# A change to a kernel

A Trainium2 kernel in Tile. Each change is traced through the code before it is run; then its result is given, and at the end why.

## The inputs

From the reference program:

~~~python
kernel_name = 'mk_flamingo_gated_d1_seqx_r2_4d1db9'
~~~

The reference program's inputs, by name, type and shape:

~~~text
x: float32 [8, 512, 512]
ctx_1024: float32 [8, 512, 512]
g_xattn: float32 [1]
g_ffn: float32 [1]
L0_xattn_Wq: float32 [512, 512]
L0_xattn_bq: float32 [512]
L0_xattn_Wk: float32 [512, 512]
L0_xattn_bk: float32 [512]
L0_xattn_Wv: float32 [512, 512]
L0_xattn_bv: float32 [512]
L0_xattn_Wo: float32 [512, 512]
L0_xattn_bo: float32 [512]
L0_ffn_Wr: float32 [512, 8]
L0_ffn_br: float32 [8]
L0_ffn_W1: float32 [8, 512, 2048]
L0_ffn_b1: float32 [8, 2048]
L0_ffn_W2: float32 [8, 2048, 512]
L0_ffn_b2: float32 [8, 512]
~~~

## The kernel

This version passes the check below. Parts that the changes do not touch are left out, as marked.

~~~python
from contextlib import ExitStack
import concourse.bass as bass
import concourse.tile as tile
from concourse import mybir
from concourse.masks import make_identity
from concourse._compat import with_exitstack
F32 = mybir.dt.float32
BF16 = mybir.dt.bfloat16
I32 = mybir.dt.int32
AF = mybir.ActivationFunctionType
ALU = mybir.AluOpType
AX = mybir.AxisListType
PSUM = bass.MemoryType.PSUM
DRAM = bass.MemoryType.DRAM
P = 128
B, S, D = 8, 512, 512
NH, HD = 16, 32
QH = P // HD
DC = D // P
TT = S // P
NT = B * TT
E, HID = 8, 2048
HC = HID // P
CAP = 615
CH = 308
C2 = 2 * CH
NST = 5
COLS = [min(P, C2 - s * P) for s in range(NST)]
BL = 32
LB = [c // DC for c in COLS]
ROWS = [P, P, P, P, 112]
SPARE = NST * P
EPS = 1e-5
SCALE = 1.0 / float(HD) ** 0.5
BITS = 30
LEVEL = 3
NC = (1 << LEVEL) - 1
NONE = 1024
@with_exitstack
def gated_block(ctx: ExitStack, tc: tile.TileContext, a: dict, out: bass.AP):
    nc = tc.nc
    const = ctx.enter_context(tc.tile_pool(name="const", bufs=1))
    keep = ctx.enter_context(tc.tile_pool(name="keep", bufs=1))
    dram = ctx.enter_context(tc.tile_pool(name="dram", bufs=1, space=DRAM))
    ident = const.tile([P, P], F32, name="ident")
    make_identity(nc, ident)
    nhalf = const.tile([P, 1], F32, name="nhalf")
    nc.gpsimd.memset(nhalf, -0.5)
    def rows_of(ap, n, name):
        t = const.tile([P, n], F32, name=name)
        nc.sync.dma_start(out=t, in_=ap.partition_broadcast(P))
        return t
    logits = keep.tile([P, NT, E], F32, name="logits")
    probs_e = keep.tile([P, NT, E], F32, name="probs_e")
    gate = keep.tile([P, NT, E], F32, name="gate")
    xn_rows = dram.tile([B * S + SPARE, D + E], F32, name="xn_rows")
# ... lines 57 to 60 left out
    br_c = const.tile([P, 1], F32, name="br_c")
    wr = const.tile([P, DC, HD], F32, name="wr")
    wr_last = const.tile([P, DC, HD], F32, name="wr_last")
    for t in (br_c, wr, wr_last):
        nc.gpsimd.memset(t, 0.0)
    def iota(name, shape, pattern, base=0, per_row=0, dt=F32):
        t = const.tile(shape, dt, name=name)
        nc.gpsimd.iota(
            t, pattern, base=base, channel_multiplier=per_row, allow_small_or_imprecise_dtypes=True
        )
        return t
# ... lines 72 to 78 left out
    behind = const.tile([P, P], BF16, name="behind")
    nc.vector.tensor_scalar(behind, lane, row_no, -1.0, ALU.is_le, ALU.mult)
    all_p = const.tile([P, P], BF16, name="all_p")
    nc.gpsimd.memset(all_p, 1.0)
    ones = const.tile([P, NT], F32, name="ones")
    nc.gpsimd.memset(ones, 1.0)
    steps = iota("steps", [P, NC], [[1, NC]], base=1, dt=I32)
    def late_loads(none):
        for j in range(TT):
            nc.sync.dma_start(out=br_c[j * HD : j * HD + E, :], in_=a["br"].rearrange("(e o) -> e o", o=1))
        for t, name in ((wr, "Wr_p"), (wr_last, "Wr")):
            nc.sync.dma_start(out=t[:, :, :E], in_=a[name].rearrange("(c p) e -> p c e", p=P))
        for s in range(NST):
            r = slice(B * S + s * P, B * S + (s + 1) * P)
            nc.sync.dma_start(out=xn_rows[r, :D], in_=none)
            nc.sync.dma_start(out=xn_rows[r, D:], in_=none[:, :E])
            nc.sync.dma_start(out=out[r, :], in_=none)
    chosen = {}
    def choose_max(pool, b):
        mx = pool.tile([P, TT], F32, tag="mx", name="mx")
        lg = logits[:, b * TT : (b + 1) * TT, :]
        nc.vector.tensor_reduce(mx, lg, AX.X, ALU.max)
        pr = probs_e[:, b * TT : (b + 1) * TT, :]
        nc.vector.tensor_tensor(pr, lg, mx.unsqueeze(2).to_broadcast([P, TT, E]), ALU.subtract)
    def choose_exp(b):
        pr = probs_e[:, b * TT : (b + 1) * TT, :]
        nc.scalar.activation(pr, pr, AF.Exp)
    def choose_probs(pool, b):
        pr = probs_e[:, b * TT : (b + 1) * TT, :]
        sm = pool.tile([P, TT], F32, tag="sm", name="sm")
        nc.vector.tensor_reduce(sm, pr, AX.X, ALU.add)
        nc.vector.reciprocal(sm, sm)
        nc.vector.tensor_tensor(pr, pr, sm.unsqueeze(2).to_broadcast([P, TT, E]), ALU.mult)
        weight = pool.tile([P, TT, E], F32, tag="weight", name="weight")
        nc.gpsimd.tensor_scalar(weight, pr, tg_f, None, ALU.mult)
        nc.sync.dma_start(
            out=xn_rows[b * S : (b + 1) * S, D:].rearrange("(j p) e -> p j e", p=P), in_=weight
        )
    def choose_largest(pool, b, k):
        shape = [P, TT, E]
        p = probs_e[:, b * TT : (b + 1) * TT, :]
        if k:
            rest = pool.tile(shape, F32, tag="rest", name="rest", bufs=2)
            nc.vector.scalar_tensor_tensor(rest, chosen[b, 0], -2.0, p, ALU.mult, ALU.add)
            p = rest
        m = pool.tile([P, TT], F32, tag="m", name="m")
        nc.vector.tensor_reduce(m, p, AX.X, ALU.max)
        oh = chosen[b, k] = pool.tile(shape, F32, tag=f"oh{k}", name=f"oh{k}")
        nc.vector.tensor_tensor(oh, p, m.unsqueeze(2).to_broadcast(shape), ALU.is_equal)
        nc.vector.scalar_tensor_tensor(
            oh, oh, -float(E), e_m8.unsqueeze(1).to_broadcast(shape), ALU.mult, ALU.add
        )
        nc.vector.tensor_reduce(m, oh, AX.X, ALU.min)
        nc.vector.tensor_tensor(
            oh, e_m16.unsqueeze(1).to_broadcast(shape), m.unsqueeze(2).to_broadcast(shape), ALU.is_equal
        )
    def choose_gates(b):
        oh0, oh1 = chosen.pop((b, 0)), chosen.pop((b, 1))
        g = gate[:, b * TT : (b + 1) * TT, :]
        nc.vector.tensor_tensor(oh0, oh0, oh1, ALU.add)
        nc.vector.tensor_tensor(g, probs_e[:, b * TT : (b + 1) * TT, :], oh0, ALU.mult)
        nc.vector.scalar_tensor_tensor(g, oh0, -1.0, g, ALU.add, ALU.add)
    with ExitStack() as at:
        wts = at.enter_context(tc.tile_pool(name="wts", bufs=1))
        acts = at.enter_context(tc.tile_pool(name="acts", bufs=2))
        probs = at.enter_context(tc.tile_pool(name="probs", bufs=2))
        small = at.enter_context(tc.tile_pool(name="small", bufs=4))
        ps_s = at.enter_context(tc.tile_pool(name="ps_s", bufs=2, space=PSUM))
        ps_t = at.enter_context(tc.tile_pool(name="ps_t", bufs=2, space=PSUM))
        ps_p = at.enter_context(tc.tile_pool(name="ps_p", bufs=1, space=PSUM))
        ps_o = at.enter_context(tc.tile_pool(name="ps_o", bufs=1, space=PSUM))
        x_in, ctx_t, xn_t, q_t, k_t, v_s, o_t = {}, {}, {}, {}, {}, {}, {}
        w = {}
        def load_w(n, first=0, end=D):
            if first == 0:
                w[n] = wts.tile([P, DC, D], F32, name=f"w{n}")
            o = slice(first, end)
            nc.sync.dma_start(
                out=w[n][:, :, o], in_=a[f"W{n}_t"][:, o].rearrange("(c p) o -> p c o", p=P)
            )
        def load_ctx(b, parts=1):
            ctx_t[b] = acts.tile([P, DC, S], F32, tag="ctx_t", name=f"ctx_t{b}")
            src = a["ctx_t"][b].rearrange("(c p) s -> p c s", p=P)
            n = DC // parts
            for i in range(parts):
                r = slice(i * n, (i + 1) * n)
                nc.sync.dma_start(out=ctx_t[b][:, r, :], in_=src[:, r, :])
        def load_x(b, j, use, of=None):
            of = of or use
            t = acts.tile([P, D], F32, tag=f"x_{of}", name=f"x_{of}", bufs=2 + of)
            nc.sync.dma_start(out=t, in_=a["x1" if use == 1 else "x"][b, j * P : (j + 1) * P, :])
            x_in[use, b, j] = t
        def load_bias(n):
            t = wts.tile([P, DC], F32, name=f"b{n}")
            nc.sync.dma_start(out=t, in_=a[f"b{n}_t"])
            return t
        stat = {}
        def norm_stats(key, src):
            mv = small.tile([P, 2], F32, name="mv")
            st = small.tile([P, 6], F32, name="bnst")
            nc.vector.bn_stats(st, src)
            nc.vector.bn_aggr(mv, st)
            rstd = small.tile([P, 1], F32, name="rstd")
            nc.vector.tensor_scalar(rstd, mv[:, 1:2], EPS, None, ALU.add)
            nc.gpsimd.tensor_tensor(rstd, rstd, nhalf, ALU.pow)
            stat[key] = (src, mv, rstd)
        def norm_apply(key, to=None):
            src, mv, rstd = stat.pop(key)
            xn, of = src, src
            if to is not None:
                xn, of = to, src.rearrange("p (g k) -> p g k", g=DC)
            nc.vector.tensor_scalar(xn, of, mv[:, 0:1], rstd, ALU.subtract, ALU.mult)
            return xn
        pair_of, laid_n = {}, {}
        def apply_part(key, k, j):
            if j % 2 == 0:
                pair_of[k] = probs.tile([P, DC, 2, P], F32, tag="xn_q", name="xn_q", bufs=1)
            to = pair_of[k][:, :, j % 2, :]
            norm_apply(key, to)
            return to
        def lay(of, tag, bufs):
            to = probs.tile([P, DC, 2, P], F32, tag=tag, name=tag, bufs=bufs)
            for g in range(DC):
                nc.sync.dma_start(
                    out=to[g * BL : (g + 1) * BL].rearrange("p q h k -> p (q h k)"),
                    in_=of[:, g].rearrange("p h k -> p (h k)"),
                )
            return to
        def turn_squares(to, of):
            nc.vector.transpose(
                to.rearrange("p c (q j) -> p q c j", q=DC), of.rearrange("p q (c i) -> p q c i", c=DC)
            )
        def turned(src):
            pt = ps_t.tile([P, DC, P], F32, tag="pt", name="pt")
            for c in range(DC):
                nc.tensor.transpose(pt[:, c, :], src[:, c * P : (c + 1) * P], ident)
            return pt
        rows_n = {}
        def ln1_stats(b, j):
            norm_stats((1, b, j), x_in.pop((1, b, j)))
        def ln1_apply(b, j):
            key = (1, b, j)
            if b == 0:
                rows_n[key] = norm_apply(key)
                return
            apply_part(key, (1, b), j)
            if j % 2:
                laid_n[1, b] = lay(pair_of.pop((1, b)), "laid_n", 1)
        def ln1_turn(b, j):
            if j == 0:
                xn_t[b] = acts.tile([P, DC, S], F32, tag="xn_t", name=f"xn_t{b}")
            if b == 0:
                pt = turned(rows_n.pop((1, b, j)))
                nc.scalar.copy(xn_t[b][:, :, cols(j)], pt)
                return
            laid = laid_n.pop((1, b))
            for h in range(2):
                turn_squares(xn_t[b][:, :, cols(j + h)], laid[:, :, h])
        def ln2_stats(b, j):
            norm_stats((2, b, j), x_in[2, b, j])
        def ln2_apply(b, j):
            key, k = (2, b, j), (2, b)
            r = slice((b * TT + j) * P, (b * TT + j + 1) * P)
            x = x_in.pop(key)
            if b == B - 1:
                xn = acts.tile([P, D], F32, tag="x_1", name="xn", bufs=3)
                rows_n[key] = xn
                xn = norm_apply(key, xn.rearrange("p (g k) -> p g k", g=DC))
            else:
                xn = apply_part(key, k, j)
                if j % 2:
                    laid_n[k] = lay(pair_of.pop(k), "laid_n", 1)
            nc.sync.dma_start(out=out[r, :], in_=x)
            nc.sync.dma_start(out=xn_rows[r, :D].rearrange("p (g k) -> p g k", g=DC), in_=xn)
        def ln2_turn(b, j):
            if j == 0:
                rows_n[3, b] = probs.tile([P, DC, TT, P], F32, tag="xn2_t", name="xn2_t", bufs=1)
            if b == B - 1:
                pt = turned(rows_n.pop((2, b, j)))
                nc.scalar.copy(rows_n[3, b][:, :, j, :], pt)
                return
            laid = laid_n.pop((2, b))
            for h in range(2):
                turn_squares(rows_n[3, b][:, :, j + h, :], laid[:, :, h])
        def route(b):
            xt = rows_n.pop((3, b))
            pl = ps_o.tile([P, S], F32, tag="po", name="pl")[:, :P]
            for c in range(DC):
                for j in range(TT):
                    nc.tensor.matmul(
                        pl[j * HD : (j + 1) * HD, :],
                        lhsT=(wr_last if b == B - 1 else wr)[:, c, :],
                        rhs=xt[:, c, j, :],
                        start=(c == 0),
                        stop=(c == DC - 1),
                    )
            lt = small.tile([P, P], F32, name="lt", bufs=1)
            to = lt
            if b < B - 1:
                to, pl = lt.rearrange("p (j q) -> p q j", q=DC), pl.rearrange("p (q j) -> p q j", q=DC)
            nc.scalar.activation(to, pl, AF.Identity, bias=br_c)
            rows_n[4, b] = lt
        def route_turn(b):
            pl = ps_o.tile([P, S], F32, tag="po", name="pl_t")[:, :P]
            nc.tensor.transpose(pl, rows_n.pop((4, b)), ident)
            nc.vector.tensor_copy(
                logits[:, b * TT : (b + 1) * TT, :], pl.rearrange("p (j e) -> p j e", j=TT)[:, :, :E]
            )
        def group(lhs, rhs, ps=None):
            if ps is None:
                ps = ps_p.tile([P, S], F32, tag="pj", name="pj")
            for ic in range(DC):
                nc.tensor.matmul(ps, lhsT=lhs(ic), rhs=rhs(ic), start=(ic == 0), stop=(ic == DC - 1))
            return ps
        def cols(i):
            return slice(i * P, (i + 1) * P)
        def proj_q(b, c, ps=None):
            ps = group(lambda ic: w["q"][:, ic, cols(c)], lambda ic: xn_t[b][:, ic, :], ps)
            q_t[b, c] = acts.tile([P, S], F32, tag="q_t", name="q_t")
            nc.scalar.activation(q_t[b, c], ps, AF.Identity, bias=bq[:, c : c + 1], scale=SCALE)
        def proj_k(b, c, ps=None):
            ps = group(lambda ic: w["k"][:, ic, cols(c)], lambda ic: ctx_t[b][:, ic, :], ps)
            k_t[b, c] = acts.tile([P, S], F32, tag="k_t", name="k_t")
            nc.scalar.activation(
                k_t[b, c].rearrange("p (g c i) -> p c g i", g=DC, c=DC),
                ps.rearrange("p (c g i) -> p c g i", g=DC, c=DC),
                AF.Identity,
                bias=bk[:, c : c + 1],
            )
        def proj_v(b, j, ps=None):
            if j == 0:
                v_s[b] = acts.tile([P, TT, D], F32, tag="v_s", name=f"v_s{b}")
            ps = group(lambda ic: ctx_t[b][:, ic, cols(j)], lambda ic: w["v"][:, ic, :], ps)
            nc.vector.tensor_tensor(v_s[b][:, j, :], ps, bv_b, ALU.add)
        def add_bo(b, j):
            x = x_in[2, b, j]
            nc.gpsimd.tensor_tensor(x, x, bo_b, ALU.add)
        def proj_o(b, j, ps=None):
            x = x_in[2, b, j]
            ps = group(lambda ic: o_t[b][:, ic, cols(j)], lambda ic: w["o"][:, ic, :], ps)
            nc.vector.scalar_tensor_tensor(x, ps, tg_x, x, ALU.mult, ALU.add)
        p_sb, laid_p, p_t, sums = {}, {}, {}, {}
        def scores(u):
            b, c, qc = u
            if qc == 0:
                sums[b, c] = small.tile([P, TT, QH], F32, name="sums", bufs=2)
            ps = [ps_s.tile([P, 2, S], F32, tag="s", name="s") for _ in range(2)]
            for i in range(QH):
                r = slice(i * HD, (i + 1) * HD)
                nc.tensor.matmul(
                    ps[i // 2][:, i % 2, :],
                    lhsT=q_t[b, c][r, cols(qc)],
                    rhs=k_t[b, c][r, :],
                    start=True,
                    stop=True,
                )
            nm = small.tile([P, QH], F32, name="nm")
            for i in (1, 0):
                nc.vector.tensor_reduce(nm[:, 2 * i : 2 * i + 2], ps[i], AX.X, ALU.max, negate=True)
            return ps, nm
        def soften(u, ps, nm):
            b, c, qc = u
            by_part = probs.tile([P, DC, 2, P], F32, tag="by_part", name="by_part")
            p_sb[u] = probs.tile([P, 2, S], F32, tag="pr", name="pr")
            for i in (2, 3, 0, 1):
                of = ps[i // 2][:, i % 2, :]
                if i < 2:
                    to = p_sb[u][:, i, :].rearrange("p (c g k) -> p g c k", c=DC, g=DC)
                    of = of.rearrange("p (g c k) -> p g c k", c=DC, g=DC)
                else:
                    to, of = by_part[:, :, i - 2, :], of.rearrange("p (g k) -> p g k", g=DC)
                nc.scalar.activation(
                    to, of, AF.Exp, bias=nm[:, i : i + 1], accum_out=sums[b, c][:, qc, i : i + 1]
                )
            laid_p[u] = lay(by_part, "laid_p", 2)
        def turn_heads(u):
            b, c, qc = u
            if qc == 0:
                p_t[b, c] = [
                    probs.tile([P, TT, S], F32, tag=f"p_t{i}", name=f"p_t{i}", bufs=1) for i in range(QH)
                ]
            pr = p_sb.pop(u)
            for i in range(2):
                pt = turned(pr[:, i, :])
                nc.scalar.copy(
                    p_t[b, c][i][:, :, cols(qc)].rearrange("p c (q j) -> p c q j", q=DC),
                    pt.rearrange("p c (j q) -> p c q j", q=DC),
                )
        def turn_laid_heads(u):
            b, c, qc = u
            laid = laid_p.pop(u)
            for i in range(2, QH):
                turn_squares(p_t[b, c][i][:, :, cols(qc)], laid[:, :, i - 2])
        def weighted(b, c):
            if c == 0:
                o_t[b] = acts.tile([P, DC, S], F32, tag="o_t", name=f"o_t{b}")
            rc = small.tile([P, TT, QH], F32, name="rc", bufs=2)
            nc.vector.reciprocal(rc, sums.pop((b, c)))
            wide = small.tile([P, TT, QH, HD], F32, name="wide", bufs=1)
            nc.gpsimd.tensor_copy(wide, rc.unsqueeze(3).to_broadcast([P, TT, QH, HD]))
            po = ps_o.tile([P, S], F32, tag="po", name="po")
            pts = p_t.pop((b, c))
            for kc in range(TT):
                for i in range(QH):
                    h = QH * c + i
                    nc.tensor.matmul(
                        po[i * HD : (i + 1) * HD, :],
                        lhsT=v_s[b][:, kc, h * HD : (h + 1) * HD],
                        rhs=pts[i][:, kc, :],
                        start=(kc == 0),
                        stop=(kc == TT - 1),
                    )
            return po, wide
        def divide(b, c, po, wide):
            pt = ps_t.tile([P, TT, P], F32, tag="pt", name="pt_r")
            for qc in range(TT):
                nc.tensor.transpose(pt[:, qc, :], wide[:, qc, :, :].rearrange("p h d -> p (h d)"), ident)
            over = probs.tile([P, S], F32, tag="over", name="over", bufs=1)
            nc.scalar.copy(
                over.rearrange("p (t q j) -> p t q j", t=TT, q=DC),
                pt.rearrange("p t (j q) -> p t q j", q=DC),
            )
            nc.vector.tensor_tensor(o_t[b][:, c, :], po, over, ALU.mult)
        pre, main, more, late = {}, {}, {}, {}
        def put(table, b, t, f, *args):
            n = b * DC * TT + t
            assert n < B * DC * TT
            table.setdefault(n, []).append((f, *args))
        def put_ln2(b, b_at, project, apply, turn, when):
            for j in range(TT):
                put(more, b_at, project[j] - 4, add_bo, b, j)
                put(main, b_at, project[j], proj_o, b, j)
                put(pre, b_at, project[j] + 1, ln2_stats, b, j)
                put(pre, b_at, apply[j], ln2_apply, b, j)
            for k in range(2):
                put(late, b_at, turn[k], ln2_turn, b, 2 * k)
            put(more, b_at, when[0], route, b)
            put(more, b_at, when[1], route_turn, b)
            put(pre, b_at, when[2], choose_max, small, b)
            put(more, b_at, when[2], choose_exp, b)
            put(pre, b_at, when[3], choose_probs, small, b)
            if len(when) > 4:
                put(pre, b_at, when[4], choose_largest, small, b, 0)
                put(pre, b_at, when[5], choose_largest, small, b, 1)
                put(pre, b_at, when[6], choose_gates, b)
        for b in range(B):
            for c in range(DC):
                t = c * TT
                if b * DC + c + 1 < B * DC:
                    put(main, b, t, proj_q, *divmod(b * DC + c + 1, DC))
                    put(main, b, t + 1, proj_k, *divmod(b * DC + c + 1, DC))
                if b + 1 < B:
                    put(main, b, t + 2, proj_v, b + 1, c)
            if b + 1 < B:
                if b:
                    when = (19, 21, 22, 23, 25, 26, 27)
                    put_ln2(b - 1, b, (3, 7, 11, 15), (9, 10, 16, 17), (11, 18), when)
                for j, (at_stats, at_apply) in enumerate(((1, 3), (2, 4), (4, 6), (6, 7))):
                    put(pre, b, at_stats, ln1_stats, b + 1, j)
                    put(pre, b, at_apply, ln1_apply, b + 1, j)
                    if j % 2:
                        put(late, b, at_apply + 1, ln1_turn, b + 1, j - 1)
        put_ln2(B - 2, B - 1, (2, 3, 6, 7), (4, 5, 8, 9), (6, 10), (11, 13, 14, 15))
        def loads(b, c, qc):
            if (c, qc) == (2, 2) and b + 2 < B:
                load_ctx(b + 2, DC)
            if (b, c, qc) == (B - 1, 0, 2):
                load_x(b - 1, 2, 2)
                load_x(b - 1, 3, 2)
            if (c, qc) == (1, 0) and b + 1 < B:
                load_x(b + 1, 3, 1)
            if qc == 0:
                if b + 1 < B and c == 0:
                    load_x(b + 1, 2, 1)
                if b + 2 < B and c == 3:
                    for j in range(2):
                        load_x(b + 2, j, 1)
                if c == DC - 1:
                    load_x(b, 0, 2)
                    if b == B - 2:
                        load_x(b, 1, 2)
                elif 0 < b < B - 1:
                    load_x(b - 1, c + 1, 2)
        with tc.manual_schedule():
# ... lines 463 to 466 left out
            bv_b = wts.tile([P, D], F32, name="bv_b")
# ... lines 468 to 478 left out
            bo_b = wts.tile([P, D], F32, name="bo_b")
            nc.sync.dma_start(out=bo_b, in_=a["bo"].partition_broadcast(P))
            none = acts.tile([P, D], F32, tag="x_2", name="none", bufs=4)
# ... lines 482 to 484 left out
            def other():
                return ps_o.tile([P, S], F32, tag="po", name="pj_o")
# ... lines 487 to 493 left out
            ln1_stats(0, 3)
            ln1_apply(0, 2)
            proj_v(0, 1)
            ln1_turn(0, 0)
            ln1_apply(0, 3)
            for j in range(1, TT):
                ln1_turn(0, j)
            proj_q(0, 0, other())
            units = [(b, c, qc) for b in range(B) for c in range(DC) for qc in range(TT)]
            soften(units[0], *scores(units[0]))
            proj_v(0, 2)
            proj_v(0, 3, other())
            nc.gpsimd.tensor_scalar(bo_b, bo_b, tg_x, None, ALU.mult)
            for n, u in enumerate(units):
                b, c, qc = u
                loads(b, c, qc)
                nxt = units[n + 1] if n + 1 < len(units) else None
                if nxt:
                    ps, nm = scores(nxt)
                for f, *args in pre.pop(n, ()):
                    f(*args)
                if n and qc == 0:
                    out_of = units[n - 1][:2]
                    po_wide = weighted(*out_of)
                turn_heads(u)
                if nxt:
                    soften(nxt, ps, nm)
                for f, *args in main.pop(n, ()):
                    f(*args)
                if n and qc == 0:
                    divide(*out_of, *po_wide)
                for f, *args in more.pop(n, ()):
                    f(*args)
                turn_laid_heads(u)
                for f, *args in late.pop(n, ()):
                    f(*args)
            last = B - 1
            for j in range(1, TT):
                load_x(last, j, 2)
            for j in range(TT):
                add_bo(last, j)
            divide(last, DC - 1, *weighted(last, DC - 1))
            choose_largest(small, last - 1, 0)
            choose_largest(small, last - 1, 1)
            choose_gates(last - 1)
            assert not pre and not main and not more and not late
            banks = [ps_s.tile([P, 2, S], F32, tag="s", name="s_o")[:, 0, :] for _ in range(2)]
            banks.append(ps_p.tile([P, S], F32, tag="pj", name="pj"))
            banks.append(ps_o.tile([P, S], F32, tag="po", name="po"))
            def project(j):
                proj_o(last, j, banks[j])
                ln2_stats(last, j)
                ln2_apply(last, j)
            project(0)
            project(1)
            project(2)
            ln2_turn(last, 0)
            project(3)
            for j in range(1, TT):
                ln2_turn(last, j)
            route(last)
            route_turn(last)
# ... lines 556 to 561 left out
            nc.scalar.activation(small.tile([P, 1], F32, name="idle"), tg_f, AF.Silu)
    rt = ctx.enter_context(tc.tile_pool(name="rt", bufs=1))
    hot = ctx.enter_context(tc.tile_pool(name="hot", bufs=2))
    wp = ctx.enter_context(tc.tile_pool(name="wp", bufs=1))
    ps_h = ctx.enter_context(tc.tile_pool(name="ps_h", bufs=6, space=PSUM))
    ps_x = ctx.enter_context(tc.tile_pool(name="ps_x", bufs=2, space=PSUM))
    tt, stt, ts = nc.vector.tensor_tensor, nc.vector.scalar_tensor_tensor, nc.vector.tensor_scalar
    tt_g = nc.gpsimd.tensor_tensor
    def rtile(name, shape, dt=F32):
        return rt.tile(shape, dt, name=name)
# ... lines 572 to 575 left out
    NP = HC // 2
    def sums_of(a11, a12, a21, a22, s1, s2, s4):
        tt_g(s1, a21, a22, ALU.add)
        tt_g(s2, s1, a11, ALU.subtract)
        tt_g(a21, a11, a21, ALU.subtract)
        tt_g(s4, a12, s2, ALU.subtract)
    w1, s1w = {}, {}
    def load_w1(e, i):
        t = wp.tile([P, DC, 2, P], F32, tag="w1", name="w1", bufs=4)
        for g in range(2):
            c0 = (i + g * NP) * P
            nc.sync.dma_start(
                out=t[:, :, g, :], in_=a["W1"][e, :, c0 : c0 + P].rearrange("(c p) h -> p c h", p=P)
            )
        w1[e, i] = t
    def sum_w1(e, i):
        t = w1[e, i]
        s = wp.tile([P, 3, 2, P], F32, tag="s1w", name="s1w", bufs=2)
        sums_of(t[:, 0:2, 0, :], t[:, 2:4, 0, :], t[:, 0:2, 1, :], t[:, 2:4, 1, :], s[:, 0], s[:, 1], s[:, 2])
        s1w[e, i] = s
    w2, s2w = {}, {}
    def load_w2(e, m, k, g, bufs):
        t = wp.tile([P, NP, P], F32, tag=f"w2_{k}{g}", name=f"w2_{k}{g}", bufs=bufs)
        r, c0 = slice(k * NP * P, (k + 1) * NP * P), (m + g * DC // 2) * P
        nc.sync.dma_start(out=t, in_=a["W2"][e, r, c0 : c0 + P].rearrange("(c p) d -> p c d", p=P))
        w2[e, m, k, g] = t
    def sum_w2(e, m):
        a = [w2[e, m, k, g] for g in range(2) for k in range(2)]
        s2w[e, m] = [wp.tile([P, NP, P], F32, tag=f"s2w{i}", name=f"s2w{i}") for i in range(3)]
        for i in range(0, NP, 2):
            sums_of(*(t[:, i : i + 2] for t in (*a, *s2w[e, m])))
    slots = rtile("slots", [P, E, NST], I32)
    found = {}
    def candidates(e):
        thr = hot.tile([P, 1], I32, tag="thr", name="thr", bufs=4)
        nc.vector.memset(thr, 0)
        cand = hot.tile([P, NC], I32, tag="cand", name="cand")
        ts(cand, steps, BITS - LEVEL, None, ALU.logical_shift_left)
        found[e] = (BITS - LEVEL, thr, cand, None)
        count(e)
    def count(e):
        shift, thr, cand, _ = found[e]
        mask = hot.tile([P, NC, NT], BF16, tag="mask", name="mask")
# ... lines 619 to 624 left out
        cnt = hot.tile([P, NC], BF16, tag="cnt", name="cnt")
# ... lines 626 to 628 left out
    def narrow(e):
        shift, thr, _, cnt = found[e]
        ps = ps_x.tile([P, NC], F32, tag="x", name="cnt_ps")
        nc.tensor.matmul(ps, lhsT=all_p, rhs=cnt, start=True, stop=True)
        if shift:
            ahead = hot.tile([P, NC], I32, tag="ahead", name="ahead")
            ts(ahead, steps, shift - LEVEL, None, ALU.logical_shift_left)
            tt(ahead, ahead, thr.to_broadcast([P, NC]), ALU.bitwise_or)
        reach = hot.tile([P, NC], F32, tag="reach", name="reach")
        part = hot.tile([P, 1], F32, tag="part", name="part")
        ts(reach, ps, float(CAP), None, ALU.is_ge, ALU.add, accum_out=part)
        bits = hot.tile([P, 1], I32, tag="bits", name="bits")
        ts(bits, part, float(1 << shift), None, ALU.mult)
        if shift:
            cand = hot.tile([P, NC], I32, tag="cand", name="cand")
            tt(cand, ahead, bits.to_broadcast([P, NC]), ALU.bitwise_or)
        nxt = hot.tile([P, 1], I32, tag="thr", name="thr", bufs=4)
# ... lines 646 to 651 left out
    def above(e):
        thr = found[e].bitcast(F32)
        kept[e] = hot.tile([P, 2, NT], BF16, tag="kept", name="kept")
        ts(kept[e][:, 0], gate[:, :, e], thr, None, ALU.is_gt)
        ts(kept[e][:, 1], gate[:, :, e], thr, None, ALU.is_equal)
    def places(e):
        k = kept.pop(e)
        flat = k.rearrange("p i u -> p (i u)")
        ps = ps_x.tile([P, 2, 2, NT], F32, tag="x", name="rank_ps")
        nc.tensor.matmul(ps[:, 0].rearrange("p i u -> p (i u)"), lhsT=all_p, rhs=flat, start=True, stop=True)
        nc.tensor.matmul(ps[:, 1].rearrange("p i u -> p (i u)"), lhsT=behind, rhs=flat, start=True, stop=True)
        run = hot.tile([P, 2, NT], F32, tag="run", name="run")
        for i in range(2):
            nc.vector.tensor_tensor_scan(run[:, i], ones, ps[:, 0, i], 0.0, ALU.mult, ALU.add)
        n = hot.tile([P, 2], F32, tag="n", name="n")
# ... lines 667 to 669 left out
        place = hot.tile([P, 2, NT], F32, tag="place", name="place")
# ... lines 671 to 673 left out
        pos = hot.tile([P, NT], I32, tag="pos", name="pos")
        stt(pos, place[:, 0], float(NONE), place[:, 1], ALU.add, ALU.add)
        hl = hi_lo[e] = hot.tile([P, 2, NT], I32, tag="hi_lo", name="hi_lo")
# ... lines 677 to 680 left out
    def one_hot(e, g):
        u0 = g * step
        if g == 0:
            bt = by_tile[e] = hot.tile([P, 3, NT, NST], BF16, tag="by_tile", name="by_tile")
# ... lines 685 to 693 left out
        by_lane[e, g] = hot.tile([P, step, P], BF16, tag="by_lane", name="by_lane")
# ... lines 695 to 700 left out
    def slot_tokens(e, g):
        u0 = g * step
        if g == 0:
            slot_ps[e] = ps_h.tile([P, 3, NST], F32, tag="ps", name="slot_ps")
# ... lines 705 to 713 left out
        if g == 3:
            at = hot.tile([P, 3, NST], F32, tag="at", name="at")
            nc.vector.tensor_copy(at, ps)
            tok = hot.tile([P, NST], F32, tag="tok", name="tok")
# ... lines 718 to 724 left out
    def gather(e):
        xg[e] = []
        for s in range(NST):
            t = ex.tile([P, D + E], F32, tag="xg", name="xg", bufs=NST)
            nc.gpsimd.indirect_dma_start(
                out=t,
                out_offset=None,
                in_=xn_rows[:, :],
                in_offset=bass.IndirectOffsetOnAxis(ap=slots[:, e, s : s + 1], axis=0),
            )
            xg[e].append(t)
    laid, rows_out = {}, {}
    def lay_in(e, s):
        t = laid[e, s] = ex.tile([P, D], F32, tag="laid", name="laid", bufs=3)
        for g in range(DC):
            nc.sync.dma_start(out=t[g * BL : (g + 1) * BL, :], in_=xg[e][s][:, g * P : (g + 1) * P])
    def turn_laid(e, s):
        if s == 0:
            xg_t[e] = ex.tile([P, DC, C2 + DC * 2], F32, tag="xg_t", name="xg_t")
            gates[e] = ex.tile([P, NST], F32, tag="gates", name="gates", bufs=2)
# ... lines 745 to 753 left out
    def lay_out(e, s):
        t = ex.tile([P, D], F32, tag="laid", name="laid", bufs=3)
        to = t.rearrange("p (q c i) -> p q c i", q=DC, c=DC)
# ... lines 757 to 763 left out
        rows_out[e, s] = ex.tile([P, D], F32, tag="eo", name="eo", bufs=3)
# ... lines 765 to 770 left out
    def in_order(e):
        for to, of in ((last_gates, gates[e]), (last_slots, slots[:, e, :])):
            for s, n in ((slice(0, NST - 1), BL), (slice(NST - 1, NST), LB[-1])):
                for q in range(DC):
                    nc.sync.dma_start(out=to[q * n : (q + 1) * n, s], in_=of[q : n * DC : DC, s])
            r = slice(COLS[-1], ROWS[-1])
            nc.sync.dma_start(out=to[r, NST - 1 :], in_=of[r, NST - 1 :])
    def put_laid(e, s):
        m = ROWS[s]
        eo = rows_out.pop((e, s))
        nc.scalar.activation(eo[:m, :], eo[:m, :], AF.Copy, scale=gates[e][:m, s : s + 1])
        put(e, s, eo, slots[:, e, :])
    def turn(e, s):
        if s == 0:
            xg_t[e] = ex.tile([P, DC, C2 + DC * 2], F32, tag="xg_t", name="xg_t")
            gates[e] = ex.tile([P, NST], F32, tag="gates", name="gates", bufs=2)
        t, m = xg[e][s], COLS[s]
        pt = ps_x.tile([P, DC, P], F32, tag="x", name="pt_x")
# ... lines 789 to 791 left out
        to = xg_t[e][:, :, s * P : s * P + m].rearrange("p c (q j) -> p c q j", q=DC)
# ... lines 793 to 797 left out
    def sums_t(b11, b12, b21, b22, t1, t2, t4):
        tt(t1, b12, b11, ALU.subtract)
        tt(t2, b22, t1, ALU.subtract)
        tt(b12, b22, b12, ALU.subtract)
        tt(t4, b21, t2, ALU.subtract)
    def sum_x(e):
        x = xg_t[e]
        t = tg[e] = ex.tile([P, 3, 2, CH], F32, tag="tg", name="tg")
        sums_t(x[:, 0:2, lhalf], x[:, 0:2, rhalf], x[:, 2:4, lhalf], x[:, 2:4, rhalf], t[:, 0], t[:, 1], t[:, 2])
    def product(lhs, rhs, ps=None, middle=None):
        onto = ps is not None
        if not onto:
            ps = ps_h.tile([P, CH], F32, tag="ps", name="ps")
        n = len(lhs)
        for k in range(n):
            if middle and k == n // 2:
                middle()
            nc.tensor.matmul(
                ps,
                lhsT=lhs[k],
                rhs=rhs[k],
                start=(k == 0 and not onto),
                stop=(k == n - 1),
                skip_group_check=onto,
            )
        return ps
    def temp(name, bufs=2):
        return ex.tile([P, CH], F32, tag=name, name=name, bufs=bufs)
    def up(e, i, hook):
# ... lines 827 to 831 left out
        def silu(q, g, src):
            hh[q, i] = ex.tile([P, CH], F32, tag=f"h{q}_{i}", name=f"h{q}_{i}")
            j = e * HC + i + g * NP
            nc.scalar.activation(hh[q, i], src, AF.Silu, bias=b1[:, j : j + 1])
# ... lines 836 to 841 left out
        def go_on():
            silu("11", 0, c11)
            hook(1)
# ... lines 845 to 847 left out
        def third():
            return product([s[:, 2, k, :] for k in k0], [x[:, k, rhalf] for k in k1])
        def fifth():
            return product([s[:, 0, k, :] for k in k0], [t[:, 0, k, :] for k in k0])
# ... lines 852 to 855 left out
        u2 = temp("u2")
        nc.scalar.copy(u2, p1)
        if not first:
            go_on()
            p5 = fifth()
# ... lines 861 to 863 left out
        u3 = temp("u3")
        nc.scalar.copy(u3, p1)
        c22 = temp("c", 3)
        tt(c22, p5, u3, ALU.add)
        silu("22", 1, c22)
        if not first:
            p3 = third()
        c12 = temp("c", 3)
        tt(c12, p3, v, ALU.add)
        silu("12", 0, c12)
        hook(3)
        product([w[:, k, 1, :] for k in k1], [t[:, 2, k, :] for k in k0], p1)
        silu("21", 1, p1)
    def sum_h(e, i):
        hh = h[e]
        for q in ("t1", "t2", "t4"):
            hh[q, i] = ex.tile([P, CH], F32, tag=f"h{q}_{i}", name=f"h{q}_{i}")
        sums_t(*(hh[q, i] for q in ("11", "12", "21", "22", "t1", "t2", "t4")))
    def down(e, m, hook):
        hh = h[e]
        if m == 0:
            o = o_t[e] = ex.tile([P, DC, NST * P], F32, tag="o_t", name="o_t")
# ... lines 886 to 891 left out
        more = nxt[0] < E
        done = []
        def middle():
            hook(len(done) - 0.5)
        def prod(lhs, q, ps=None, part=middle):
            ps = product([lhs[:, i, :] for i in range(NP)], [hh[q, i] for i in range(NP)], ps, part)
            done.append(q)
            return ps
        def load(k, g, bufs):
            if more:
                load_w2(*nxt, k, g, bufs)
# ... lines 903 to 926 left out
        def third(part=middle):
            p3 = prod(s4, "22", None, part)
            stt(o[:, m, rhalf], p3, bias[0], v, ALU.add, ALU.add)
# ... lines 930 to 941 left out
    def put_rows(e, s):
        m = ROWS[s]
        pt = ps_x.tile([P, D], F32, tag="x", name="pt_o")
        for c in range(DC):
            nc.tensor.transpose(pt[:m, c * P : (c + 1) * P], o_t[e][:, c, s * P : s * P + m], ident)
        eo = ex.tile([P, D], F32, tag="eo", name="eo", bufs=3)
# ... lines 948 to 953 left out
        put(e, s, eo, last_slots)
    def put(e, s, eo, to):
        m = ROWS[s]
        put = nc.gpsimd.indirect_dma_start(
            out=out[:, :],
            out_offset=bass.IndirectOffsetOnAxis(ap=to[:m, s : s + 1], axis=0),
            in_=eo[:m, :],
            in_offset=None,
            compute_op=ALU.add,
        ).ins
        if e == E - 1:
            for other in scattered:
                tc.declare_no_dep(put, other, reason="other rows")
            scattered.append(put)
    with tc.manual_schedule():
# ... lines 969 to 973 left out
        ex = ctx.enter_context(tc.tile_pool(name="ex", bufs=1))
# ... lines 975 to 985 left out
        idle = ps_h.tile([P, P], F32, tag="ps", name="idle")
        def busy(n):
            for _ in range(n):
                nc.tensor.matmul(idle, lhsT=ident, rhs=ident, start=True, stop=True)
# ... lines 990 to 994 left out
        def routing(e):
            yield lambda: candidates(e)
            for _ in range(BITS // LEVEL - 1):
                yield lambda: narrow(e)
            yield lambda: (narrow(e), above(e))
            yield lambda: places(e)
            for g in range(4):
                yield lambda g=g: (one_hot(e, g), g and slot_tokens(e, g - 1))
            yield lambda: (slot_tokens(e, 3), gather(e))
        left = [step for e in range(1, E) for step in routing(e)]
        def route_on():
            if left:
                left.pop(0)()
        for e in range(E):
            def in_up(i, n):
                if n == 3:
                    if e and 0 < i <= NST:
                        put_laid(e - 1, i - 1)
                    if e == 0 or i > 1:
                        route_on()
                    return
                if e == 0 and i in (2, 4, 6):
                    route_on()
                if i and i < NP:
                    sum_h(e, i - 1)
                if i + 3 < NP:
                    load_w1(e, i + 3)
                if 0 < i < NP - 1:
                    sum_w1(e, i + 1)
                if e and i < NST:
                    lay_out(e - 1, i)
                if e == 0 and i == 0:
                    turn(0, 3)
                    turn(0, 4)
                    sum_x(0)
                    sum_w1(0, 1)
                if e == 0 and i == 5:
                    sum_w2(0, 0)
                if e == E - 1 and i == NP - 1:
                    in_order(e)
# ... lines 1035 to 1066 left out
def kernel(**inputs):
# ... lines 1068 to 1071 left out
    def chunks(v, axis, *parts):
        a, b = v.shape[:axis], v.shape[axis + 1 :]
        return v.reshape(*a, *parts, *b).swapaxes(axis, axis + 1).reshape(v.shape)
# ... lines 1075 to 1100 left out
    aps = {
        k.removeprefix("in_"): nc.dram_tensor(k, v.shape, mybir.dt.from_np(v.dtype), kind="ExternalInput").ap()
        for k, v in arrays.items()
    }
    out = nc.dram_tensor("out_x", (B * S + SPARE, D), F32, kind="ExternalOutput").ap()
# ... lines 1106 to 1110 left out
~~~

## The check

Each version is built for the chip and then run in the instruction-level simulator with its race detector on. The run must end, and the outputs must be finite and agree with the reference within bounds. A version can fail by a data race, a semaphore race, a deadlock, NaN or inf, wrong values, a read of memory that it has not written, or a refusal by the build. The simulator fills memory that was never written with NaN and refuses most reads of bytes that still belong to an earlier tile. Tile gives a tile its slot at its first write; tiles of one tag take their slots in the order in which the code first writes them, while other ready work may be reordered; a deadlock over slots is found when the kernel is built. The race detector takes semaphore waits and drains, with what follows from them, as order. Queue order serves between TensorE's matmuls and transposes, except in the row-tile case below; on another engine it does not order a compute instruction's write after an earlier compute instruction's read, whatever the distance. It also counts as data races, when nothing orders them, two engines on one PSUM bank and 32-partition quadrant, reads included; two matmuls from different row tiles of one tiling mode into one bank and quadrant; and two Pool instructions in which different Q7 cores both read or both write the same 16 partitions, the cores being counted from each operand's start partition. A wait on an engine's compute instruction covers its earlier compute instructions. Most reads of SBUF or PSUM bytes last written under another tensor's name are refused, padding included.

## Change 1, to the kernel above

~~~diff
--- before.py
+++ after.py
@@ -182,20 +182,19 @@
             nc.vector.tensor_scalar(rstd, mv[:, 1:2], EPS, None, ALU.add)
             nc.gpsimd.tensor_tensor(rstd, rstd, nhalf, ALU.pow)
             stat[key] = (src, mv, rstd)
-        def norm_apply(key, to=None):
+        def norm_apply(key, to=None, engine=nc.vector):
             src, mv, rstd = stat.pop(key)
             xn, of = src, src
             if to is not None:
                 xn, of = to, src.rearrange("p (g k) -> p g k", g=DC)
-            nc.vector.tensor_scalar(xn, of, mv[:, 0:1], rstd, ALU.subtract, ALU.mult)
+            engine.tensor_scalar(xn, of, mv[:, 0:1], rstd, ALU.subtract, ALU.mult)
             return xn
         pair_of, laid_n = {}, {}
-        def apply_part(key, k, j):
-            if j % 2 == 0:
-                pair_of[k] = probs.tile([P, DC, 2, P], F32, tag="xn_q", name="xn_q", bufs=1)
-            to = pair_of[k][:, :, j % 2, :]
-            norm_apply(key, to)
-            return to
+        def apply_pair(kind, b, k):
+            of = pair_of[kind, b] = probs.tile([P, DC, 2, P], F32, tag="xn_q", name="xn_q", bufs=1)
+            for h in range(2):
+                norm_apply((kind, b, 2 * k + h), of[:, :, h, :], nc.gpsimd)
+            laid_n[kind, b] = lay(of, "laid_n", 1)
         def lay(of, tag, bufs):
             to = probs.tile([P, DC, 2, P], F32, tag=tag, name=tag, bufs=bufs)
             for g in range(DC):
@@ -217,49 +216,38 @@
         def ln1_stats(b, j):
             norm_stats((1, b, j), x_in.pop((1, b, j)))
         def ln1_apply(b, j):
-            key = (1, b, j)
-            if b == 0:
-                rows_n[key] = norm_apply(key)
-                return
-            apply_part(key, (1, b), j)
-            if j % 2:
-                laid_n[1, b] = lay(pair_of.pop((1, b)), "laid_n", 1)
+            rows_n[1, b, j] = norm_apply((1, b, j))
         def ln1_turn(b, j):
             if j == 0:
                 xn_t[b] = acts.tile([P, DC, S], F32, tag="xn_t", name=f"xn_t{b}")
+            to = xn_t[b][:, :, cols(j)]
             if b == 0:
-                pt = turned(rows_n.pop((1, b, j)))
-                nc.scalar.copy(xn_t[b][:, :, cols(j)], pt)
-                return
-            laid = laid_n.pop((1, b))
-            for h in range(2):
-                turn_squares(xn_t[b][:, :, cols(j + h)], laid[:, :, h])
+                nc.scalar.copy(to, turned(rows_n.pop((1, b, j))))
+            else:
+                turn_squares(to, laid_n[1, b][:, :, j % 2])
         def ln2_stats(b, j):
             norm_stats((2, b, j), x_in[2, b, j])
+        def store(b, j, xn):
+            r = slice((b * TT + j) * P, (b * TT + j + 1) * P)
+            nc.sync.dma_start(out=out[r, :], in_=x_in.pop((2, b, j)))
+            nc.sync.dma_start(out=xn_rows[r, :D].rearrange("p (g k) -> p g k", g=DC), in_=xn)
+        def ln2_pair(b, k):
+            apply_pair(2, b, k)
+            for h in range(2):
+                store(b, 2 * k + h, pair_of[2, b][:, :, h, :])
         def ln2_apply(b, j):
-            key, k = (2, b, j), (2, b)
-            r = slice((b * TT + j) * P, (b * TT + j + 1) * P)
-            x = x_in.pop(key)
-            if b == B - 1:
-                xn = acts.tile([P, D], F32, tag="x_1", name="xn", bufs=3)
-                rows_n[key] = xn
-                xn = norm_apply(key, xn.rearrange("p (g k) -> p g k", g=DC))
-            else:
-                xn = apply_part(key, k, j)
-                if j % 2:
-                    laid_n[k] = lay(pair_of.pop(k), "laid_n", 1)
-            nc.sync.dma_start(out=out[r, :], in_=x)
-            nc.sync.dma_start(out=xn_rows[r, :D].rearrange("p (g k) -> p g k", g=DC), in_=xn)
+            xn = rows_n[2, b, j] = acts.tile([P, D], F32, tag="x_1", name="xn", bufs=3)
+            to = xn.rearrange("p (g k) -> p g k", g=DC)
+            norm_apply((2, b, j), to)
+            store(b, j, to)
         def ln2_turn(b, j):
             if j == 0:
                 rows_n[3, b] = probs.tile([P, DC, TT, P], F32, tag="xn2_t", name="xn2_t", bufs=1)
+            to = rows_n[3, b][:, :, j, :]
             if b == B - 1:
-                pt = turned(rows_n.pop((2, b, j)))
-                nc.scalar.copy(rows_n[3, b][:, :, j, :], pt)
-                return
-            laid = laid_n.pop((2, b))
-            for h in range(2):
-                turn_squares(rows_n[3, b][:, :, j + h, :], laid[:, :, h])
+                nc.scalar.copy(to, turned(rows_n.pop((2, b, j))))
+            else:
+                turn_squares(to, laid_n[2, b][:, :, j % 2])
         def route(b):
             xt = rows_n.pop((3, b))
             pl = ps_o.tile([P, S], F32, tag="po", name="pl")[:, :P]
@@ -389,7 +377,7 @@
                         stop=(kc == TT - 1),
                     )
             return po, wide
-        def divide(b, c, po, wide):
+        def turn_sums(b, c, wide):
             pt = ps_t.tile([P, TT, P], F32, tag="pt", name="pt_r")
             for qc in range(TT):
                 nc.tensor.transpose(pt[:, qc, :], wide[:, qc, :, :].rearrange("p h d -> p (h d)"), ident)
@@ -398,20 +386,22 @@
                 over.rearrange("p (t q j) -> p t q j", t=TT, q=DC),
                 pt.rearrange("p t (j q) -> p t q j", q=DC),
             )
+            return over
+        def divide(b, c, po, over):
             nc.vector.tensor_tensor(o_t[b][:, c, :], po, over, ALU.mult)
-        pre, main, more, late = {}, {}, {}, {}
+        pre, main, more = {}, {}, {}
         def put(table, b, t, f, *args):
             n = b * DC * TT + t
             assert n < B * DC * TT
             table.setdefault(n, []).append((f, *args))
-        def put_ln2(b, b_at, project, apply, turn, when):
+        def put_ln2(b, b_at, project, stats, pair, turn, when):
             for j in range(TT):
                 put(more, b_at, project[j] - 4, add_bo, b, j)
                 put(main, b_at, project[j], proj_o, b, j)
-                put(pre, b_at, project[j] + 1, ln2_stats, b, j)
-                put(pre, b_at, apply[j], ln2_apply, b, j)
+                put(pre, b_at, stats[j], ln2_stats, b, j)
+                put(pre, b_at, turn[j], ln2_turn, b, j)
             for k in range(2):
-                put(late, b_at, turn[k], ln2_turn, b, 2 * k)
+                put(more, b_at, pair[k], ln2_pair, b, k)
             put(more, b_at, when[0], route, b)
             put(more, b_at, when[1], route_turn, b)
             put(pre, b_at, when[2], choose_max, small, b)
@@ -431,14 +421,21 @@
                     put(main, b, t + 2, proj_v, b + 1, c)
             if b + 1 < B:
                 if b:
-                    when = (19, 21, 22, 23, 25, 26, 27)
-                    put_ln2(b - 1, b, (3, 7, 11, 15), (9, 10, 16, 17), (11, 18), when)
-                for j, (at_stats, at_apply) in enumerate(((1, 3), (2, 4), (4, 6), (6, 7))):
+                    put_ln2(
+                        b - 1,
+                        b,
+                        (3, 7, 11, 15),
+                        (8, 9, 13, 16),
+                        (11, 16),
+                        (13, 14, 18, 19),
+                        (20, 22, 23, 24, 26, 27, 28),
+                    )
+                for j, (at_stats, at_turn) in enumerate(((1, 5), (2, 6), (4, 9), (7, 10))):
                     put(pre, b, at_stats, ln1_stats, b + 1, j)
-                    put(pre, b, at_apply, ln1_apply, b + 1, j)
-                    if j % 2:
-                        put(late, b, at_apply + 1, ln1_turn, b + 1, j - 1)
-        put_ln2(B - 2, B - 1, (2, 3, 6, 7), (4, 5, 8, 9), (6, 10), (11, 13, 14, 15))
+                    put(pre, b, at_turn, ln1_turn, b + 1, j)
+                for k, t in enumerate((3, 7)):
+                    put(more, b, t, apply_pair, 1, b + 1, k)
+        put_ln2(B - 2, B - 1, (2, 3, 6, 7), (3, 4, 7, 8), (4, 8), (6, 7, 10, 11), (11, 13, 14, 15))
         def loads(b, c, qc):
             if (c, qc) == (2, 2) and b + 2 < B:
                 load_ctx(b + 2, DC)
@@ -504,39 +501,42 @@
             proj_v(0, 2)
             proj_v(0, 3, other())
             nc.gpsimd.tensor_scalar(bo_b, bo_b, tg_x, None, ALU.mult)
+            ready = None
             for n, u in enumerate(units):
                 b, c, qc = u
                 loads(b, c, qc)
                 nxt = units[n + 1] if n + 1 < len(units) else None
                 if nxt:
                     ps, nm = scores(nxt)
+                if ready:
+                    divide(*ready)
+                    ready = None
                 for f, *args in pre.pop(n, ()):
                     f(*args)
                 if n and qc == 0:
                     out_of = units[n - 1][:2]
-                    po_wide = weighted(*out_of)
+                    po, wide = weighted(*out_of)
                 turn_heads(u)
                 if nxt:
                     soften(nxt, ps, nm)
                 for f, *args in main.pop(n, ()):
                     f(*args)
                 if n and qc == 0:
-                    divide(*out_of, *po_wide)
+                    ready = *out_of, po, turn_sums(*out_of, wide)
                 for f, *args in more.pop(n, ()):
                     f(*args)
                 turn_laid_heads(u)
-                for f, *args in late.pop(n, ()):
-                    f(*args)
             last = B - 1
             for j in range(1, TT):
                 load_x(last, j, 2)
             for j in range(TT):
                 add_bo(last, j)
-            divide(last, DC - 1, *weighted(last, DC - 1))
+            po, wide = weighted(last, DC - 1)
+            divide(last, DC - 1, po, turn_sums(last, DC - 1, wide))
             choose_largest(small, last - 1, 0)
             choose_largest(small, last - 1, 1)
             choose_gates(last - 1)
-            assert not pre and not main and not more and not late
+            assert not pre and not main and not more
             banks = [ps_s.tile([P, 2, S], F32, tag="s", name="s_o")[:, 0, :] for _ in range(2)]
             banks.append(ps_p.tile([P, S], F32, tag="pj", name="pj"))
             banks.append(ps_o.tile([P, S], F32, tag="po", name="po"))
@@ -863,6 +863,7 @@
         product([w[:, k, 1, :] for k in k0], [x[:, k, rhalf] for k in k0], p1)
         u3 = temp("u3")
         nc.scalar.copy(u3, p1)
+        hook(2)
         c22 = temp("c", 3)
         tt(c22, p5, u3, ALU.add)
         silu("22", 1, c22)
@@ -1007,9 +1008,11 @@
                 left.pop(0)()
         for e in range(E):
             def in_up(i, n):
-                if n == 3:
+                if n == 2:
                     if e and 0 < i <= NST:
                         put_laid(e - 1, i - 1)
+                    return
+                if n == 3:
                     if e == 0 or i > 1:
                         route_on()
                     return
~~~

### Trace

1. Hunks in order.
 - `norm_apply` gains `engine`. `apply_part` becomes `apply_pair`, which makes one `xn_q` tile (bufs=1), normalises two halves on GpSimd and lays them into `laid_n` (bufs=1).
 - `ln1_apply` is now the row form only. `ln1_turn` and `ln2_turn` turn one j each. `store` and `ln2_pair` are split out.
 - `divide` is split into `turn_sums` (tags `pt`, `over`) and a single multiply that reads `po`.
 - `put_ln2` gets separate `stats` and `pair` times. `when` moves from (19, 21, 22, ...) to (20, 22, 23, ...), and `late` is removed.
 - The main loop defers `divide` to the next unit through `ready`.
 - `hook(2)` is added in `up`, and `put_laid` moves from hook 3 to hook 2.

2. GpSimd operands. `engine.tensor_scalar(xn, of, mv[:, 0:1], rstd, ALU.subtract, ALU.mult)` reads x, `mv` and `rstd`, all SBUF, and writes `xn_q` in SBUF. No PSUM is involved and both scalars are F32. Each instruction spans all 128 partitions, so each Q7 core keeps its own 16. `rstd` comes from an earlier full-width Pool `pow`, on the same cores. Legal.

3. Could `laid_n` with one slot be overtaken? In block b, `apply_pair(1, b+1, 0)` runs in `more` 3 and its halves are turned in `pre` 5 and 6. Pair 1 runs in `more` 7 and is turned in `pre` 9 and 10. `ln2_pair(b-1, 0)` is in `more` 11, turned at 13 and 14. `ln2_pair(b-1, 1)` is at 16, turned at 18 and 19, which are `pre` 2 and 3 of the next block, ahead of that block's `more` 3. In block 7 the pairs at 4 and 8 are turned at 6, 7 and 10, 11. The dictionary entry is overwritten only after both halves are read. `for k, t in enumerate((3, 7))` closes it.

4. `xn_q`: its readers are the four DMAs of `lay` and the two of `store`, all issued before the next `apply_pair`. No later reader exists.

5. Statistics tiles (`small`, bufs=4): allocations in a middle block are at 1, 2, 4, 7, 8, 9, 13, 16, and uses are at `more` 3, 7, 11, 16. The allocation at 8 needs the one of 1, used at 3. The one at 16 needs the one of 7, used in `more` 7. At block 7, statistics at 3 and 4 precede pair 4, and 7 and 8 precede pair 8. Enough slots.

6. `x_1` has 3 slots. For b+1, j=0 and 1 load at t=12 of block b-1, j=2 at 0, and j=3 at 4. The load at 4 takes the slot of j=0, whose last read is now `more` 3, just before. The loads at the next 12 need j=1 (read at 3) and j=2 (read at 7).
 `x_2` has 4 slots. The load of (b, 0) at 12 needs (b-1, 0), stored in `more` 11. (b, 1) at 16 needs (b-1, 1), also stored at 11. (b, 2) at 20 and (b, 3) at 24 need tiles stored at 16. At block 7, t=2 loads two tiles whose predecessors were stored at t=0. Both tags fit, by one unit in places.

7. Do statistics follow the projections? Projections 3, 7, 11, 15 against statistics 8, 9, 13, 16 hold. 2, 3, 6, 7 in `main` against 3, 4, 7, 8 in `pre` hold too.

8. `xn2_t`, one slot: made in `pre` 13, completed at 19, read by `route` in `more` 20. The next is made at 29, or at `pre` 22 (block 7, t=6) for b=6. `route_turn` at 22 precedes `choose_max` at 23. The last table index is 28 relative to b_at=6, so n = 124 < 128 and the assert holds.

9. Now `po`, pool `ps_o`, bufs=1. `weighted` at a unit with `qc == 0` makes `po` and writes it with matmuls. Previously `divide(*out_of, *po_wide)` read it in the same unit, ahead of `more`. Now that unit only does `ready = *out_of, po, turn_sums(*out_of, wide)`, and the read waits for `divide(*ready)` in unit n+1, after `scores`. Question: does anything ask for tag `po` in between?
 Users of the tag are `weighted`, `route`, `route_turn` and `other()`. The last is used only before the loop, as far as printed. `route_turn` at 22 has qc = 2 and at 13 has qc = 1; `route` for b=6 at 11 has qc = 3. At all of these `divide` is already issued. But `put(more, b_at, when[0], route, b)` with when[0] = 20 gives 20 mod 4 = 0.

10. First trip by hand: b_at=1, n = 16 + 20 = 36, so u = (2, 1, 0).
 - `if n and qc == 0`: `weighted(2, 0)` takes the only `po` slot.
 - `turn_heads`, `soften`, `main`, then `turn_sums` fills `over`; `ready` is set.
 - `more` 36: `route(0)` calls `ps_o.tile([P, S], F32, tag="po", name="pl")` and its first matmul needs the slot.
 - The holder's last reader, `tensor_tensor(o_t[b][:, c, :], po, over, ALU.mult)`, is written in unit 37.
 The old value 19 put `route` at qc = 3, and `divide` was never deferred, so this overlap is new.

11. Can the later `divide` run first anyway? It needs only `po` and `over`, so its data does not depend on `route`. Between them on VectorE in code order stand the reduces of `scores(units[38])` in unit 37, which read matmuls that follow `route(0)` in TensorE's order. With code order kept, `route`'s matmul waits for the slot, the score matmuls wait behind it, the reduces wait for those, and `divide` waits behind the reduces. That is a cycle. These lines sit in `with tc.manual_schedule():`, whose name indicates that written order is kept; every other one-slot tag checked above has its last reader written before the next first write, which fits. A scheduler free to pull `divide` ahead would escape. The same pattern recurs for b_at = 2 to 6.

12. `over` (one slot) and `pt`: `over` is written at n and read at n+1, with the next write at n+4. `pt` is read by the scalar copy at once. No problem.

13. `hook(2)`: `in_up` returns at n == 2 after `put_laid(e - 1, i - 1)`. `lay_out(e-1, i-1)` comes from an earlier step or hook and `eo` has 3 buffers. `lay_out`, parts of `up`, and `down` are partly left out. The printed lines show no earlier read than write.

14. Weighing: values, statistics and the SBUF tags hold. The single `po` slot requested by `route` at unit 36, before its holder's reader is written, is met at build time and is certain if written order is kept. The forecast is a deadlock over slots, with the remaining chance on reordering by the scheduler.

Verdict before the run: it deadlocks (chance of passing: 15 in 100).

### Result

The version deadlocked.

~~~text
DeadlockException: Deadlock detected!
Tile pl_2335 (needed by I-2336, InstMatmult from kernel.py::256) is waiting for a slot of tag 'po' of pool 'ps_o' (bufs=1); all of that tag's slots are held by po_2277.
If the tiles on a line above must be live at the same time, raise bufs= for their tag or give some of them another tag.
  line 1109, in kernel: with tile.TileContext(nc) as tc:
~~~

## Trying a fix

Steps 9 to 11 found this fault: `pl_2335` is the tile of `route`, I-2336 its first matmul, and `po_2277` the tile of `weighted` whose reader `divide(*ready)` is written one unit later. The repair must write `route` after that reader; unit 21 does, ahead of `route_turn` at 22.

~~~diff
--- before.py
+++ after.py
@@ -429,5 +429,5 @@
                         (11, 16),
                         (13, 14, 18, 19),
-                        (20, 22, 23, 24, 26, 27, 28),
+                        (21, 22, 23, 24, 26, 27, 28),
                     )
                 for j, (at_stats, at_turn) in enumerate(((1, 5), (2, 6), (4, 9), (7, 10))):
~~~

Offset 21 has qc = 1, so `divide(*ready)` is written before `route` asks for `po`. `route_turn` at 22 follows the activation that reads `pl`, and `xn2_t` is read before its next tile, in `pre` 22 at the earliest. The routes at block 7's offset 11 keep qc = 3. No table index grows. The remaining risk is a fault behind the deadlock, most likely around `hook(2)` and the left-out lines; it is small. Chance of passing: 87 in 100.

The patched version passed the check.

The run confirms that offset 21 clears the deadlock and that nothing behind it fails the check; the patched version was not run on a chip. The patch cures the fault and keeps the deferred `divide`, giving up only one unit between `route` and `route_turn`. Offset 19, after the last turns in `pre` and one unit before the next `weighted`, would also keep the order, though it was not run; so "The repair must write `route` after that reader" is too strict. "No table index grows" is false: `route`'s grows by one, while the largest index stays.

## Why change 1 failed

Rule: where written order is kept, the last reader of a one-slot tile must not be written after the first write of the next tile of its tag if, on its engine, that reader then stands behind work that waits for that write or for what is queued behind it. `bufs=1` of `ps_o` and the `divide` deferred through `ready`, behind the reduces of `scores`, bring the rule to bear. Before the change, `divide` was written ahead of `more` in its own unit, so no offset of `route` could fall between the write of `po` and its read; it stood at 19.

On a chip. The build stops while the instructions are being ordered, so no program exists and nothing reaches a chip.

The trace in hindsight. The forecast was right. Steps 9 to 11 decided it. Three side statements are false, without effect on the verdict. Step 6 puts the load of (b, 1) at 16 for every b; for b=6, `if b == B - 2:` loads it at 12, still after (5, 1) is stored in `more` 11. Step 8 calls n = 124 the last table index; that is the last only for b_at=6, and the call for block 7 reaches 112 + 15 = 127, which the assert still allows. Step 9 leaves a user of tag `po` out of its list: `banks.append(ps_o.tile([P, S], F32, tag="po", name="po"))`, which stands after the loop and after the last `divide`. Step 11 rested partly on a guess, that `tc.manual_schedule()` keeps the written order; the deadlock shows that `divide` was not pulled ahead to free the slot. Step 13 rested on left-out lines of `up`, `lay_out` and `down`. The patched version keeps `hook(2)`, the GpSimd normalisation, the statistics slots and the deferred `divide`, so the doubts about those are settled for this check. The trace named no second fault, and none showed.

To carry over. When a read of a tile in a one-slot tag is deferred to a later unit of a manually scheduled loop, list every other user of that tag and check, by its table time modulo the loop's period, that none first writes between the holder's write and its deferred read.
